# A change to a kernel

A Trainium2 kernel in raw Bass. Each change is traced through the code before it is run; then its result is given, and at the end why.

## The inputs

From the reference program:

~~~python
kernel_name = 'mk_flamingo_gated_d4_seqx_r8_7a48c4'
~~~

The reference program's inputs, by name, type and shape:

~~~text
x: float32 [8, 128, 128]
ctx_1024: float32 [8, 77, 128]
mask_Bx1xS2_ik0: int32 [8, 1, 77]
mask_Bx1xSxS2_ik1: int32 [8, 1, 128, 77]
g_xattn: float32 [4]
g_ffn: float32 [4]
L0_xattn_Wu: float32 [128, 32]
L0_xattn_Wv: float32 [128, 32]
L0_ffn_gate_w: float32 [8, 128]
L0_ffn_wg: float32 [8, 128, 176]
L0_ffn_wu: float32 [8, 128, 176]
L0_ffn_wd: float32 [8, 176, 128]
L0_ffn_swg: float32 [128, 352]
L0_ffn_swu: float32 [128, 352]
L0_ffn_swd: float32 [352, 128]
L1_xattn_Wq: float32 [128, 128]
L1_xattn_bq: float32 [128]
L1_ffn_ln_g: float32 [128]
L1_ffn_ln_b: float32 [128]
L1_ffn_router_w: float32 [128, 8]
L1_ffn_up_W: float32 [8, 128, 512]
L1_ffn_up_b: float32 [8, 512]
L1_ffn_down_W: float32 [8, 512, 128]
L1_ffn_down_b: float32 [8, 128]
L1_ffn_spec0_W: float32 [2, 512, 512]
L1_ffn_spec0_b: float32 [2, 512]
L1_ffn_ln0_g: float32 [2, 512]
L1_ffn_ln0_b: float32 [2, 512]
L1_ffn_spec1a_W: float32 [2, 512, 256]
L1_ffn_spec1a_b: float32 [2, 256]
L1_ffn_spec1b_W: float32 [2, 256, 512]
L1_ffn_spec1b_b: float32 [2, 512]
L1_ffn_ln1_g: float32 [2, 512]
L1_ffn_ln1_b: float32 [2, 512]
L1_ffn_spec2_W: float32 [2, 512, 512]
L1_ffn_spec2_b: float32 [2, 512]
L2_xattn_W: float32 [128, 256]
L2_xattn_b: float32 [128]
L2_ffn_w_gate: float32 [352, 128]
L2_ffn_w_up: float32 [352, 128]
L2_ffn_w_down: float32 [128, 352]
L3_xattn_Wq: float32 [8, 8]
L3_xattn_Wk: float32 [8, 8]
L3_xattn_Wv: float32 [8, 8]
L3_xattn_Wo: float32 [128, 128]
L3_xattn_bo: float32 [128]
L3_ffn_router_w: float32 [128, 8]
L3_ffn_router_b: float32 [8]
L3_ffn_w1: float32 [8, 128, 512]
L3_ffn_b1: float32 [8, 512]
L3_ffn_w2: float32 [8, 512, 128]
L3_ffn_b2: float32 [8, 128]
~~~

## The kernel

This version passes the check below. Parts that the changes do not touch are left out, as marked.

~~~python
import numpy as np
import concourse.bass as bass
from concourse import mybir
from contextlib import ExitStack
B, S, D = 8, 128, 128
T = B * S
KC = 77
NH, DK = 16, 8
R0 = 32
E = 8
HALF = 512
TH = HALF // S
# ... lines 13 to 23 left out
HELD = ("o_copy", "o_sum", "o_turn", "o_up", "o_scale", "z_copy", "z_low", "z_turn", "x_last", "x_gate", "y_copy", "y_back", "y_sum", "y_stats", "y_scale", "x_turn", "x_copy", "q_up", "q_copy",
# ... lines 25 to 33 left out
def plan():
# ... lines 35 to 76 left out
    scores = [dict(kind="scores")]
# ... lines 78 to 85 left out
    before = {0: strips(0), 1: strips(E0P), 3: strips(E0P + E) + strips(E0P + E + 1) + strips(E0P + E + 2) + strips(E0P + E + 3)}
    x = [(0, 0), (0, 1)] + [(p, h) for h in range(2) for p in range(1, E0P)]
    chain = lambda *kinds: [dict(kind=k) for k in kinds]
    for n in range(len(x) + 2):
# ... lines 90 to 93 left out
        if n == 0:
            r = route(0)
            order[0] += a[0:2] + chain("x_last") + a[2:3] + chain("x_gate") + r[0:10] + a[3:4] + more
# ... lines 97 to 100 left out
        elif n == E0P + 2:
            order[0] += weave(a, b, c) + chain("y_copy")
        elif n == E0P + 3:
            u = weave(a, b, c)
            order[0] += u[:3] + chain("y_back") + u[3:6] + chain("y_sum") + u[6:8] + chain("y_stats") + u[8:]
        elif n == E0P + 4:
            u = weave(a, b, c)
            order[0] += u[:4] + chain("y_scale") + u[4:8] + chain("x_turn", "x_copy") + u[8:]
        elif n == E0P + 5:
            u = weave(a, b, c)
            order[0] += u[:2] + chain("q_up", "q_copy") + u[2:]
# ... lines 112 to 142 left out
    o += u[0:3] + chain("late_scale") + u[3:4] + chain("late_stats", "late_norm") + s[0:2] + second + s[2:3] + scores
# ... lines 144 to 149 left out
        elif e % 4 == 2:
            new = strips(E0P + e + 1)
        elif e % 4 == 3:
            new = strips(E0P + e + 1, ("up", "down"))
        else:
            new = strips(E0P + e + 1)
        if e % 4 == 2 and e + 2 < E:
            new = new + strips(E0P + e + 2, ("inner",))
        if e % 4 == 0:
            o += weave(s[3:] if e == 0 else spec("spec0", 0, TH), up(e, 1), new[:4])
            k = route(1) if e == 0 else []
            o += k[0:1]
            u, k = dealt(weave(spec("spec0", 1, TH), spec("turn", 0, 4, buf=2, hi="act"), new[4:]), k[1:], 2)
            o += u
            u, k = dealt(nxt[:1] + weave(spec("turn", 1, 4, buf=3, hi="act"), down(e, 0), nxt[1:2]), k, 1)
            o += u + k
            o += weave(nxt[2:], down(e, 1))
        elif e % 4 == 1:
            o += weave(spec("spec1a", 0, 2, buf=2, hi="act"), up(e, 1), new[:3])
            o += weave(spec("spec1b", 0, TH), spec("spec1a", 1, 2, buf=3, hi="act"), new[3:])
            o += weave(spec("spec1b", 1, TH), spec("turn", 0, 4, buf=2, hi="act"), nxt[:2])
            o += nxt[2:3] + weave(down(e, 0), spec("turn", 1, 4, buf=3, hi="act"))
            o += weave(nxt[3:], down(e, 1))
        elif e % 4 == 2:
            o += weave(spec("spec2", 0, 4, buf=2, hi="act"), up(e, 1), new[:2])
            o += weave(spec("spec2", 1, 4, buf=3, hi="act"), down(e, 0), new[2:])
            o += weave(nxt, down(e, 1))
        else:
            o += weave(up(e, 1), new)
            o += down(e, 0)
            o += weave(nxt, down(e, 1))
    spread_out = []
    for s in order[1]:
        spread_out.append(s)
        if s["kind"] == "down" and s["e"] >= 2:
            spread_out += wq[:2]
            wq = wq[2:]
    order[1] = spread_out + wq
    x = [(e, h) for h in range(2) for e in range(3)] + [(e, h) for e in range(3, E) for h in range(2)]
    def up3(n):
        a = group("up", 3, *x[n], 4, buf=n % 4)
        for m in a:
            m["hi"] = "act" if m["i"] % 2 == 0 or n in (0, 3, 4) else "dve"
        return a
    def down3(n):
        g = group("down", 3, *x[n], 4, buf=n % 4)
        return g[:3] + [piece("spread", 3, *x[n], 0)] + g[3:] if n >= 2 else g
# ... lines 197 to 205 stand in the diff
    a, r = dealt(up3(4), r, 2)
    b = up3(5)
    o += a + r + b[0:4] + turned + down3(2)
    for n in range(6, len(x) + 2):
        a = up3(n) if n < len(x) else []
        c = down3(n - 3) if n < 9 else down3(n - 2)
        if n == 9:
            c = down3(6) + c
        k = (n + 3) // 2
        o += weave(a, c, strips(E0P + E + k) if n % 2 and k < E else strips(E0P + E + 4) if n == 6 else [])
    for layer in (1, 3):
        order[layer] = with_weighing(order[layer])
    spread_done = {}
    n = dict(spread=0, weigh=0, job=0, act=0, dve=0, hid=0, down=0, norm=0, strip=0, add=0)
    readers, slot_add = [], [0, 0]
    for layer in (0, 1, 3):
        for s in before[layer] + order[layer]:
            k = s["kind"]
            s["job"] = n["job"]
            if k == "split":
                n["strip"] += 1
                s["strip"] = n["strip"]
                s["area"]["ready"] = n["strip"]
                if "first" not in s["area"]:
                    s["area"]["first"] = n["strip"]
            elif k == "gate_up":
                n["act"] += 1
                n["dve"] += 1
                readers += [("act", n["act"]), ("dve", n["dve"])]
            elif k == "turn0":
                n["hid"] += 1
                readers.append(("split", n["hid"]))
            elif k in ("up", "spec1a", "spec2", "turn"):
                n["act"] += 1
                n["hid"] += 1
                readers.append(("split", n["hid"]))
            elif k in ("spec0", "spec1b"):
                n["dve"] += 1
                n["norm"] += 1
                readers.append(("dve", n["dve"]))
            elif k in ("wgt", "spread"):
                n["act"] += 1
                readers.append(("act", n["act"]))
                if k == "spread":
                    n["spread"] += 1
                    s["d"] = n["spread"]
                    spread_done[s["d"]] = n["act"]
# ... lines 253 to 270 left out
def program(nc, a, out):
# ... lines 272 to 274 left out
    BEFORE, ORDER, READERS, AREAS = plan()
    NRING = len(RING)
    LAST0, LAST1, LAST3 = ORDER[0][-1], ORDER[1][-1], ORDER[3][-1]
# ... lines 278 to 289 left out
        layer, e = (1, u - E0P) if u < E0P + E else (3, u - E0P - E)
# ... lines 291 to 305 left out
    def hidden_ready(unit, h, kinds, i):
        return max(s["hid"] for layer in ORDER for s in ORDER[layer]
                   if s["kind"] in kinds and s["unit"] == unit and s["h"] == h and s["i"] == i)
    ctx = ExitStack()
    with ctx:
# ... lines 311 to 422 left out
        PS = [ctx.enter_context(nc.psum_tensor(f"PS{i}", [128, HALF], fp32)) for i in range(8)]
# ... lines 424 to 433 left out
        xth_ready, xtl_ready = sem("xth_ready"), sem("xtl_ready")
# ... lines 435 to 443 left out
        pt_full, pt_act, pt_dve, o_full, o_done = sem("pt_full"), sem("pt_act"), sem("pt_dve"), sem("o_full"), sem("o_done")
# ... lines 445 to 466 left out
        for first in (0, B):
# ... lines 468 to 478 left out
        def unit_used(eng, unit):
            if unit < E0P:
                eng.wait_ge(y0_full, 2)
            else:
                eng.wait_ge(down_full, max(s["down"] for layer in (1, 3) for s in ORDER[layer]
# ... lines 484 to 487 left out
        def ring_bank(layer, j):
            return PS[RING[(j - ORDER[layer][0]["job"]) % NRING]]
# ... lines 490 to 555 left out
        def _(pool):
# ... lines 557 to 577 left out
            def rstd(*steps):
                for k in steps:
                    h = NORM_HALF[k]
                    c = slice(TH * h, TH * h + TH)
# ... lines 582 to 592 left out
            def mixture(layer):
                for s in ORDER[layer]:
                    if s["kind"] == "split":
                        low_part(s)
                    elif s["kind"] in ("spec0", "spec1b"):
                        i = TH * s["h"] + s["i"]
                        pool.wait_ge(tvar_ready, s["norm"])
                        g.tensor_tensor(RSTD[:, i:i + 1], VE[:, i:i + 1], MHALF[:, 0:1], ALU.pow).then_inc(trstd_ready, 1)
                    elif s["kind"] == "weigh" and 0 < s["e"] < E - 1:
                        d = s["d"]
                        pool.wait_ge(down_free, d)
                        y = XT[:, s["h"] * HALF:(s["h"] + 1) * HALF]
                        if s["add"] > 1:
                            pool.wait_ge(y_added, s["add"] - 1)
                        g.tensor_tensor(y, y, YW[:, (d % 2) * HALF:(d % 2 + 1) * HALF], ALU.add).then_inc(y_added, 1)
# ... lines 608 to 631 left out
            mixture(0)
# ... lines 633 to 638 left out
            for k in range(4):
# ... lines 640 to 643 left out
                c = slice(k * F1, (k + 1) * F1)
# ... lines 645 to 650 left out
            mixture(1)
# ... lines 652 to 669 left out
            mixture(3)
        @block.scalar
        def _(act):
# ... lines 673 to 690 left out
            def turned(k, split=False, affine=False, halves=range(2), bank=None):
                for h in halves:
                    full = PS[6 + h] if bank is None else bank
                    act.wait_ge(xnt_full, 2 * k + h + 1)
                    c = slice(h * HALF, (h + 1) * HALF)
                    for d, ready in ((XT[:, c], xt_ready), (XTh[:, c], xth_ready))[0:1 + split]:
# ... lines 697 to 708 left out
            def mixture(n, layer):
                for s_ in ORDER[layer]:
                    kind = s_["kind"]
                    if kind in ("split", "quantise", "scores", "down", "down0", "spec0", "spec1b", "weigh") or kind in HELD:
                        if kind == "o_copy":
                            heads_turned(1)
                        elif kind == "o_scale":
                            scaled(8, 1, X, XN)
                        elif kind == "z_copy":
# ... lines 718 to 753 left out
                    elif kind == "gate_up":
                        act.wait_ge(ring_full, j + 1)
                        k = s_["dve"] - 1
                        if k >= 4:
                            act.wait_ge(dve_freed, k - 3)
                        s.activation(G[:, k % 4, 0:2 * I0], bank[:, 0:2 * I0], ACT.Silu).then_inc(act_freed, 1)
                    elif kind == "turn0":
                        act.wait_ge(ring_full, j + 1)
                        rows = 128 if i < 2 else 2 * I0 - 256
                        copy(HID[s_["buf"]][0][0:rows, i * HALF:(i + 1) * HALF], bank[0:rows, :]).then_inc(act_high, 1)
                    else:
                        act.wait_ge(ring_full, j + 1)
                        scale = 1.0
                        if layer == 3:
                            func, bias = ACT.Relu, FB3[:, 4 * e + i:4 * e + i + 1]
                        elif kind == "up":
                            func, bias = ACT.Gelu, UB1[:, 4 * e + i:4 * e + i + 1]
                        elif kind == "spec1a":
                            func, bias = ACT.Gelu, SB1[:, 2 * (e // 4) + i:2 * (e // 4) + i + 1]
                        elif kind == "spec2":
                            func, bias = ACT.Gelu, SB1[:, 4 + 4 * (e // 4) + i:5 + 4 * (e // 4) + i]
                        else:
                            at = 8 * (e % 4) + 4 * (e // 4) + i
                            func = ACT.Gelu if e % 4 == 0 else ACT.Identity
                            scale, bias = LG1[:, at:at + 1], LB1[:, at:at + 1]
                        if s_["hi"] == "act":
                            s.activation(HID[s_["buf"]][0][:, i * HALF:(i + 1) * HALF], bank[:, :], func,
                                         bias=bias, scale=scale)
                        s.activation(bank[:, :], bank[:, :], func, bias=bias, scale=scale).then_inc(act_freed, 1)
            def attention(first, scale):
                g0 = first * NG
                for i in range(B * NG + BACK_LAG - 1):
                    b = first + (i - VALUE_LAG - NG) // NG
                    if b >= first and (i - VALUE_LAG) % NG == 0:
                        act.wait_ge(o_full, b + 1)
                        c = slice((b % 2) * HALF, (b % 2 + 1) * HALF)
                        copy(OT[:, c], PS[6 + b % 2][:, :]).then_inc(ot_ready, 1)
                    g = g0 + i - EVAC_LAG
                    if g0 <= g < g0 + B * NG and g % NG != NG - 1:
                        act.wait_ge(pt_full, g + 1)
                        copy(PT[:, (g % 4) * HALF:(g % 4 + 1) * HALF], PS[3 + g % 2][0:KC, :]).then_inc(pt_act, 1)
                    g = g0 + i
                    if i < B * NG:
                        act.wait_ge(sub_done, g + 1)
                        if i >= 4:
                            act.wait_ge(pt_full, g - 3)
                        s.activation(group(PB, g), group(SUB, g), ACT.Exp, scale=scale).then_inc(exp_done, 1)
                    if first and i == 26:
# ... lines 802 to 808 stand in the diff
                    if not first and i == 6:
                        scaled(2, 1, X, XN)
                    if not first and i == TH * NG + WEIGH_LAG - 2 + 2:
                        scaled(3, 0, X, XN)
                    if not first and i == TH * NG + WEIGH_LAG - 2 + 8:
                        scaled(4, 0, XN, XM)
                    if not first and i in (4, 5, 7, 9):
                        bias_row((4, 5, 7, 9).index(i))
                    if not first and i == 8:
                        turned(2, halves=(1,), bank=PS[5])
                    if not first and i == 10:
                        queries(1, PS[5])
                    if not first and 11 <= i < 11 + len(BEFORE[1]):
                        high_part(BEFORE[1][i - 11])
                    if not first and i == B * NG + 1:
                        turned(3, split=True, affine=True, halves=(0,), bank=PS[5])
            def bias_row(k):
                act.wait_ge(in_rows, 16 * len(ROWS))
                act.wait_ge(rowr_zero, 1)
                c = slice(k * F1, (k + 1) * F1)
                copy(ROWr[0:1, c], ROW[0:1, c])
                copy(ROWr[32:33, c], ROW[32:33, c]).then_inc(row_high, 1)
            def heads_turned(h, bank=PS[5]):
                act.wait_ge(ont_full, h + 1)
                copy(ONT[:, h * HALF:(h + 1) * HALF], bank[:, :]).then_inc(ont_ready, 1)
            for i in range(2):
                act.wait_ge(ctxt_full, i + 1)
                copy(CT[:, i * 4 * KC:(i + 1) * 4 * KC], PS[4 + i][:, 0:4 * KC]).then_inc(ct_ready, 1)
            scaled(0, 0, X, XN)
            act.wait_ge(in_first, 16 * len(FIRST))
            s.activation(TG[:, :], GB[:, :], ACT.Tanh).then_inc(tg_ready, 1)
            scaled(0, 1, X, XN)
            turned(0, halves=(0,))
            for i in range(2):
                act.wait_ge(a0_up, i + 1)
                copy(VP0[:, i * 4 * KC:(i + 1) * 4 * KC], PS[2 + i][0:R0, 0:4 * KC]).then_inc(a0_upc, 1)
            turned(0, halves=(1,))
            for s_ in BEFORE[0]:
                high_part(s_)
            for i in range(2):
                act.wait_ge(a0_up, i + 3)
                copy(U0T[:, i * HALF:(i + 1) * HALF], PS[i][0:R0, :]).then_inc(a0_upc, 1)
            for i in range(2):
                act.wait_ge(a0_sub, i + 1)
                c = slice(i * 4 * KC, (i + 1) * 4 * KC)
                s.activation(PB[:, c], SUB[:, c], ACT.Exp, scale=float(R0) ** -0.5).then_inc(a0_exp, 1)
            for i in range(2):
                act.wait_ge(a0_pt, i + 1)
# ... lines 857 to 863 left out
            mixture(0, 0)
            y0_out(1)
            attention(0, float(DK) ** -0.5)
            mixture(1, 1)
# ... lines 868 to 914 left out
            mixture(2, 3)
        @block.vector
        def _(dve):
# ... lines 918 to 932 left out
            def variances(n, h):
# ... lines 934 to 937 left out
                c = slice(TH * h, TH * h + TH)
# ... lines 939 to 949 left out
            def low_of_xt(n, halves=range(2)):
                for h in halves:
                    dve.wait_ge(xth_ready, 2 * n + h + 1)
                    c = slice(h * HALF, (h + 1) * HALF)
# ... lines 954 to 956 left out
            def route(n, layer, k):
# ... lines 958 to 982 left out
                elif k < 16:
                    pick, m = divmod(k - 4, 7)
                    scores = 7 if pick else (9 if layer == 3 else 2)
                    if m == 0:
                        now(v.tensor_reduce(RM[:, 0, :], rt3(scores), AX.X, ALU.max))
                    elif m == 1:
                        now(v.tensor_tensor(rt3(3), rt3(scores), per_token(RM, 0), ALU.is_equal))
# ... lines 990 to 995 left out
                    elif m == 5:
                        now(v.scalar_tensor_tensor(rt(7), rt(5), -1.0e30, rt(scores), ALU.mult, ALU.add))
# ... lines 998 to 1021 left out
            def mixture(n, layer):
                late = []
                def weigh(s):
# ... lines 1025 to 1027 left out
                    at = slice((d % 2) * HALF, (d % 2 + 1) * HALF)
# ... lines 1029 to 1055 left out
                for s in ORDER[layer]:
# ... lines 1057 to 1065 left out
                    elif kind == "gate_up":
# ... lines 1067 to 1076 left out
                        for at, width, w in parts:
                            c = slice(at, at + width)
# ... lines 1079 to 1103 left out
                    elif kind == "o_sum":
                        projection_added(1)
                        stats(8, 1, X)
                    elif kind == "z_low":
                        low_of_xt(n, (1,))
                    elif kind == "x_last":
                        low_of_xt(0, (1,))
                    elif kind == "y_sum":
                        y0_summed(0, PS[4])
                    elif kind == "y_stats":
                        stats(2, 0, X)
                    elif kind == "late_stats":
                        dve.wait_ge(xn_ready, TH * (NORM_STEP[3, 1] + 1))
                        stats(4, 1, XN)
                    elif kind == "late_norm":
                        now(stream_plus_norm(1))
                    for m in ready:
                        tile_scale(m)
            def stream(h):
                return X[:, TH * h:TH * h + TH, :].rearrange("p b d -> p (b d)")
            def y0_summed(h, bank):
                dve.wait_ge(y_turned, h + 1)
                now(v.tensor_tensor(stream(h), bank[:, :], stream(h), ALU.add))
            def second_half_normed(i):
                if i == 2:
                    y0_summed(1, PS[5])
                elif i == 3:
                    moments(1, X)
                elif i == 4:
                    variances(2, 1)
            def summed(n):
                def arrive(h):
                    dve.wait_ge(y_turned, 2 * n + h + 1)
                    now(v.tensor_tensor(stream(h), PS[6 + h][:, :], stream(h), ALU.add))
                return arrive
            def gated(full, bank, gain):
                def arrive(h):
                    dve.wait_ge(full, h + 1)
                    now(v.scalar_tensor_tensor(stream(h), PS[bank + h][:, :], gain, stream(h), ALU.mult, ALU.add))
                return arrive
            def projection_added(h):
                dve.wait_ge(bias_added, h + 1)
                dve.wait_ge(wo_full, h + 1)
                now(v.scalar_tensor_tensor(stream(h), PS[5][:, :], tg(3), stream(h), ALU.mult, ALU.add))
            def projected_half(i):
                if i == 29:
                    projection_added(0)
                elif i == 30:
# ... lines 1152 to 1158 stand in the diff
                return v.scalar_tensor_tensor(stream(h), xn, tg(5), stream(h), ALU.mult, ALU.add)
            def first_half_normed(i):
                if i == 1:
                    moments(0, X)
                elif i == 2:
                    variances(3, 0)
                elif i == 6:
                    dve.wait_ge(xn_ready, TH * (NORM_STEP[3, 0] + 1))
                    moments(0, XN)
                elif i == 7:
                    variances(4, 0)
                elif i == 10:
                    step(stream_plus_norm(0))
            def attention(first, layer):
                g0 = first * NG
                def bank(g):
                    return PS[SCORE_BANK[first][g - g0]][:, 0:GH * KC].rearrange("p (h k) -> p h k", h=GH)
                def peak(g):
                    dve.wait_ge(s_full, g + 1)
                    v.tensor_reduce(MX[:, (g % 4) * GH:(g % 4 + 1) * GH], bank(g), AX.X, ALU.max).then_inc(max_done, 1)
                def below(g):
                    dve.wait_ge(max_done, g + 1)
                    if g - g0 >= 4:
                        dve.wait_ge(exp_done, g - 3)
                    top = MX[:, (g % 4) * GH:(g % 4 + 1) * GH].rearrange("p (h o) -> p h o", o=1)
                    v.tensor_tensor(group(SUB, g).rearrange("p (h k) -> p h k", h=GH), bank(g),
                                    top.to_broadcast([128, GH, KC]), ALU.subtract).then_inc(sub_done, 1)
                def evacuate(g):
                    dve.wait_ge(pt_full, g + 1)
                    v.tensor_copy(PT[:, (g % 4) * HALF:(g % 4 + 1) * HALF], PS[3 + g % 2][0:KC, :]).then_inc(pt_dve, 1)
                def weighted(b):
                    if b > first:
                        dve.wait_ge(o_done, b)
                    dve.wait_ge(back_full, b + 1)
                    o = PS[6 + b % 2][:, :].rearrange("p (h d) -> p h d", h=NH)
                    now(v.reciprocal(RC[:, :], o[:, :, DK]))
                    t = b - first
                    rc = RC[:, :].rearrange("p (h o) -> p h o", o=1).to_broadcast([128, NH, DK])
                    if layer == 1:
                        now(v.scalar_tensor_tensor(o[:, :, 0:DK], o[:, :, 0:DK], ANY[:, t:t + 1], rc, ALU.mult, ALU.mult))
                        y = X[:, t, :].rearrange("p (h d) -> p h d", h=NH)
                        v.tensor_tensor(y, o[:, :, 0:DK], y, ALU.add).then_inc(o_done, 1)
                        dve.wait_ge(o_done, b + 1)
                    else:
                        v.tensor_tensor(ON[:, t * D:(t + 1) * D].rearrange("p (h d) -> p h d", h=NH), o[:, :, 0:DK],
                                        rc, ALU.mult).then_inc(o_done, 1)
                for i in range(B * NG + WEIGH_LAG):
# ... lines 1206 to 1224 left out
            def quantise_step(k, src, n, parts=128, scratch=None):
                nb = n // QB
                p = slice(0, parts)
# ... lines 1228 to 1249 left out
            def scaled_back(dst, n, parts=128, scratch=None):
                nb = n // QB
                p = slice(0, parts)
# ... lines 1253 to 1314 left out
            mixture(0, 0)
            attention(0, 1)
            stats(3, 1, X)
            mixture(1, 1)
# ... lines 1319 to 1347 left out
                    down_added(p - 1)
                    dve.wait_ge(f2_t, 2 * p)
                scaled_back(HQ, 2 * I2).then_inc(f2_q, 1)
                dve.wait_ge(f2_q, p + 1)
            stats(7, 0, X)
            down_added(B // 2 - 1)
            stats(7, 1, X)
            attention(B, 3)
            mixture(2, 3)
            for h in range(2):
                dve.wait_ge(y_turned, 4 + h + 1)
                v.tensor_tensor(stream(h), PS[6 + h][:, :], stream(h), ALU.add).then_inc(x_done, 1)
        @block.tensor
        def _(pe):
            t_ = nc.tensor
            def mm(o, l, r, start=True, stop=True):
                return t_.matmul(o, l, r, start=start, stop=stop)
            def mm3(o, l, r, start, stop):
                mm(o, l[0], r[0], start, False)
                mm(o, l[0], r[1], False, False)
                return mm(o, l[1], r[0], False, stop)
            def keep_clock(n, bank=PS[5]):
                for _ in range(n):
                    mm(bank[:, :], identb[:, :], MB1[:, 0:HALF])
            def turn(k, src, ready, halves=range(2), bank=None):
                for h in halves:
                    full = PS[6 + h] if bank is None else bank
                    for t in range(TH):
                        i = TH * h + t
                        ready(i)
                        last = t_.transpose(full[:, t * S:(t + 1) * S], src(i), ident[:, :])
                    last.then_inc(xnt_full, 1)
            def y0_back(h, bank):
                pe.wait_ge(y0_copied, h + 1)
                for t in range(TH):
                    at = h * HALF + t * S
                    last = t_.transpose(bank[:, t * D:(t + 1) * D], XT[:, at:at + S], ident[:, :])
                last.then_inc(y_turned, 1)
            def queries(h, bank):
                pe.wait_ge(in_small, SMALL_IN)
                pe.wait_ge(xt_ready, 4 + h + 1)
                mm(bank[:, :], WQ1[:, :], XT[:, h * HALF:(h + 1) * HALF]).then_inc(q_full, 1)
            def normed(n, buf):
                return lambda i: buf[:, i, :], lambda i: pe.wait_ge(xn_ready, TH * NORM_STEP[n, i // TH] + i % TH + 1)
            def logits(n, w, k, bank=PS[4]):
                for t in range(B):
                    if t % TH == 0:
# ... lines 1395 to 1401 stand in the diff
                        pe.wait_ge(*reader(j - NRING))
                    elif RING[j - start] < 6:
                        if layer == 3:
                            pe.wait_ge(sub_done, 2 * B * NG)
                    else:
                        if layer == 0:
                            pe.wait_ge(xth_ready, first_xtl + 1)
# ... lines 1409 to 1418 stand in the diff
                        elif kind == "z_turn":
                            turn(7, *normed(8, XN), halves=(1,), bank=PS[5])
                        elif kind == "x_last":
                            turn(1, *normed(1, XN), halves=(1,), bank=PS[5])
                        elif kind == "x_gate":
                            logits(0, GW0[:, :], 1)
                        elif kind == "y_back":
                            y0_back(0, PS[4])
                        elif kind == "x_turn":
                            turn(2, *normed(2, XN), halves=(0,), bank=PS[4])
                        elif kind == "q_up":
                            queries(0, PS[4])
                        continue
                    if kind == "second":
                        turn(3, *normed(4, XM), halves=(1,), bank=PS[5])
                        continue
                    if kind == "scores":
                        if layer == 1:
                            logits(n, RW1[:, :], 3)
                        else:
                            pe.wait_ge(xth_ready, first_xtl + 2)
                            logits(n, RW3[:, :], 7, PS[5])
                        continue
                    e, h, i, j, u = s["e"], s["h"], s["i"], s["job"], s["unit"]
                    x = (XTh[:, h * HALF:(h + 1) * HALF], XTl[:, h * HALF:(h + 1) * HALF])
                    def cols(pair, c0, n, p=128):
                        return tuple(m[0:p, c0:c0 + n] for m in pair)
                    def use(kind):
                        r = area_of(u, kind)
                        if i == 0:
                            pe.wait_ge(lo_done, r["ready"])
                        return r
                    if kind == "gate_up":
                        if i == 0:
                            pe.wait_ge(xtl_ready, first_xtl + h + 1)
                        xt = cols(x, i * S, S)
                        for m, name in enumerate(("gate", "up")):
                            w = weights(use(name), 0, 2 * I0)
                            mm3(ring(j + m)[:, 0:2 * I0], xt, w, True, True).then_inc(ring_full, 1)
                    elif kind == "turn0":
                        rows = 128 if i < 2 else 2 * I0 - 256
                        if i == 0:
                            pe.wait_ge(dve_freed, max(m["dve"] for m in ORDER[0] if m["kind"] == "gate_up"
                                                      and m["e"] == e and m["h"] == h))
                        o = ring(j)
                        for t in range(TH):
                            at = t * 2 * I0 + i * 128
# ... lines 1466 to 1478 left out
                    elif kind == "up":
                        w = weights(use("up"), i * 128, (i + 1) * 128)
                        pe.wait_ge(xtl_ready, first_xtl + h + 1)
# ... lines 1482 to 1492 left out
                    elif kind in ("spec0", "spec1b"):
# ... lines 1494 to 1502 left out
                        for f in range(nf):
                            if e == 0 and h == 0 and i == 0 and f == nf - 1:
                                keep_clock(7, PS[4])
# ... lines 1506 to 1510 left out
                    elif kind == "turn":
                        if i == 0:
                            pe.wait_ge(dve_freed, max(m["dve"] for m in ORDER[1] if m["kind"] in ("spec0", "spec1b")
# ... lines 1514 to 1519 left out
                    elif kind == "wgt":
                        o = ring(j)
                        if h == 0:
                            if layer == 3:
                                keep_clock(5, o)
# ... lines 1525 to 1528 left out
                    elif kind == "spread":
                        o = ring(j)
                        if e == 0 and h == 0:
                            if layer == 3:
                                keep_clock(8, o)
# ... lines 1534 to 1558 left out
            def attention(first, mb):
# ... lines 1560 to 1562 left out
                def products(g):
# ... lines 1564 to 1572 left out
                    r = slice((g % NG) * GH * DK, (g % NG + 1) * GH * DK)
# ... lines 1574 to 1578 left out
                def scores(i):
                    some = (i,) if not paired(first, i) else (i, i + 1) if i % 2 == 0 else ()
                    if first and 26 <= i < 29:
                        pe.wait_ge(sub_done, g0 + SCORE_AFTER[first][i] + 1)
                        keep_clock(1, PS[SCORE_BANK[first][i]])
# ... lines 1584 to 1592 left out
                    if g - g0 >= 2:
                        pe.wait_ge(*copied_out(g - 2))
                    for m in range(GH):
                        last = t_.transpose(PS[3 + g % 2][0:KC, m * S:(m + 1) * S],
                                            group(PB, g)[:, m * KC:(m + 1) * KC], ident[:, :])
                    last.then_inc(pt_full, 1)
                def values(g):
                    b, t = g // NG, g // NG - first
                    pe.wait_ge(*copied_out(g))
                    if g % NG == 0 and t >= 2:
                        pe.wait_ge(o_done, b - 1)
                    tokens = slice((g % NG) * S, (g % NG + 1) * S)
                    for m in range(GH):
                        h = (g % NG) * GH + m
                        c = slice(h * (DK + 1), (h + 1) * (DK + 1))
                        at = (g % 4) * HALF + m * S
                        last = mm(PS[6 + b % 2][m * DV:m * DV + DK + 1, tokens], V1[:, t, c], PT[:, at:at + S])
                    if g % NG == NG - 1:
                        last.then_inc(o_full, 1)
                def values_back(b):
                    pe.wait_ge(ot_ready, b + 1)
                    for k in range(NG):
                        at = (b % 2) * HALF + k * S
                        last = t_.transpose(PS[6 + b % 2][:, k * GH * DV:(k + 1) * GH * DV], OT[:, at:at + S], ident[:, :])
                    last.then_inc(back_full, 1)
                for i in range(B * NG + BACK_LAG):
                    if not first:
                        second_half(i)
                    if i < B * NG:
                        scores(i)
                    if i < TURN_LAG:
                        keep_clock(3, PS[7])
                    if not first and i in IDLE:
                        pe.wait_ge(sub_done, g0 + B * NG - 3)
                        keep_clock(IDLE[i], PS[SCORE_BANK[first][B * NG - 4]])
                    for k in due(i, TURN_LAG):
                        transposes(g0 + k)
                    for k in due(i, VALUE_LAG):
                        values(g0 + k)
                    b = first + (i - BACK_LAG) // NG
                    if b >= first and (i - BACK_LAG) % NG == NG - 1:
                        values_back(b)
                    if first:
                        first_half(i)
            def first_half(i):
                if i == 25:
                    pe.wait_ge(sub_done, B * NG + PAIRS[B])
# ... lines 1640 to 1652 stand in the diff
                elif i == 9:
                    turn(2, *normed(2, XN), halves=(1,), bank=PS[5])
                elif i == 12:
                    queries(1, PS[5])
                elif i == B * NG + 3:
                    turn(3, *normed(4, XM), halves=(0,), bank=PS[5])
            def heads_turned(h, bank=PS[5]):
                pe.wait_ge(o_done, B + TH * (h + 1))
                for t in range(TH):
                    b = TH * h + t
                    last = t_.transpose(bank[:, t * S:(t + 1) * S], ON[:, b * D:(b + 1) * D], ident[:, :])
                last.then_inc(ont_full, 1)
            def projected(h):
                out3 = lambda t: PS[5][:, t * D:(t + 1) * D]
                pe.wait_ge(ont_ready, h + 1)
                for t in range(TH):
                    b = TH * h + t
                    last = mm(out3(t), ONT[:, b * S:(b + 1) * S], WO3[:, :])
                last.then_inc(wo_full, 1)
            pe.wait_ge(pool_const, 6)
            pe.wait_ge(in_ctx, 16)
            for b in range(B):
                last = t_.transpose(PS[4 + b // 4][:, (b % 4) * KC:(b % 4 + 1) * KC], CTX[:, b, :], ident[0:KC, 0:KC])
                if b % 4 == 3:
                    last.then_inc(ctxt_full, 1)
            for i in range(2):
                turn(0, *normed(0, XN), halves=(i,))
                pe.wait_ge(ct_ready, i + 1)
                if i == 0:
                    pe.wait_ge(in_first, 16 * len(FIRST))
                mm(PS[2 + i][0:R0, 0:4 * KC], Wv[:, :], CT[:, i * 4 * KC:(i + 1) * 4 * KC]).then_inc(a0_up, 1)
            for i in range(2):
                pe.wait_ge(xt_ready, i + 1)
                mm(PS[i][0:R0, :], Wu[:, :], XT[:, i * HALF:(i + 1) * HALF]).then_inc(a0_up, 1)
            pe.wait_ge(const_copied, 2)
            pe.wait_ge(a0_upc, 2)
            keep_clock(2, PS[2])
            pe.wait_ge(a0_upc, 4)
            for b in range(B):
                last = mm(PS[4 + b // 4][:, (b % 4) * KC:(b % 4 + 1) * KC], U0T[:, b * S:(b + 1) * S], VP0[:, b * KC:(b + 1) * KC])
                if b % 4 == 3:
                    last.then_inc(a0_s, 1)
            keep_clock(4, PS[2])
            for b in range(B):
                pe.wait_ge(a0_exp, b // 4 + 1)
                last = t_.transpose(PS[6 + b // 4][0:KC, (b % 4) * S:(b % 4 + 1) * S], PB[:, b * KC:(b + 1) * KC], ident[:, :])
                if b % 4 == 3:
                    last.then_inc(a0_pt, 1)
            keep_clock(1, PS[2])
# ... lines 1702 to 1706 left out
            keep_clock(12)
            turn(1, *normed(1, XN), halves=(0,))
            keep_clock(7)
            mixture(0, 0, 0)
            pe.wait_ge(v1_ready, 1)
            attention(0, MB1)
            mixture(1, 1, 2)
# ... lines 1714 to 1736 left out
            keep_clock(7)
# ... lines 1738 to 1740 left out
            keep_clock(2)
            stream_part(0)
            keep_clock(6)
# ... lines 1744 to 1757 left out
                    t_.transpose(PS[2 + m][:, c * 128:c * 128 + k], W2R[0:k, m, c, :], ident[0:k, 0:k])
            wd = W2R[:, 2, :, :].rearrange("p c k -> p (c k)")
            for c in range(3):
                k = min(128, I2 - 128 * c)
                last = t_.transpose(PS[4][0:k, c * D:(c + 1) * D], wd[:, c * 128:c * 128 + k], ident[:, :])
            last.then_inc(wq_full, 1)
            quantised = lambda i: XQ[:, i * D:(i + 1) * D], lambda i: pe.wait_ge(xq_ready, i // TH + 1)
            pe.wait_ge(xn_ready, 6 * B + TH)
            keep_clock(14)
            turn(5, *quantised, halves=(0,))
            pe.wait_ge(wq_copied, 1)
            def up2(p):
                if p % 2 == 0:
                    pe.wait_ge(xt_ready, 10 + p // 2 + 1)
                for t in (2 * p, 2 * p + 1):
                    m = 2 * (t % 2)
                    if p >= 1:
                        pe.wait_ge(f2_used, t - 1)
                    mm(PS[m][:, 0:I2], XT[:, t * S:(t + 1) * S], W2Q[:, 0:I2])
                    mm(PS[m + 1][:, 0:I2], XT[:, t * S:(t + 1) * S], W2Q[:, I2:2 * I2]).then_inc(f2_up, 1)
            up2(0)
            turn(5, *quantised, halves=(1,))
            for p in range(B // 2):
                if p + 1 < B // 2:
                    up2(p + 1)
                if p == 0:
                    pe.wait_ge(xt_ready, 12)
                keep_clock((12, 12, 14, 18)[p])
                pe.wait_ge(f2_q, p + 1)
                for t in (2 * p, 2 * p + 1):
                    for c in range(3):
                        k = min(128, I2 - 128 * c)
                        last = t_.transpose(PS[4 + t % 2][0:k, c * S:(c + 1) * S],
                                            HQ[:, (t % 2) * I2 + c * 128:(t % 2) * I2 + c * 128 + k], ident[:, :])
                    last.then_inc(f2_t, 1)
                for t in (2 * p, 2 * p + 1):
                    pe.wait_ge(f2_tc, t + 1)
                    for c in range(3):
                        k = min(128, I2 - 128 * c)
                        at = 3 * S * (t % 2) + c * S
                        last = mm(PS[6 + t % 2][:, 0:D], HQT[0:k, at:at + S], W2Q[0:k, 2 * I2 + c * D:2 * I2 + (c + 1) * D], c == 0, c == 2)
                    last.then_inc(f2_down, 1)
            keep_clock(16)
            pe.wait_ge(f2_added, B)
            turn(6, *normed(7, XN))
            for i in range(2):
                pe.wait_ge(xt_ready, 12 + i + 1)
                mm(PS[i][:, :], BD3[:, 0, :], XT[:, i * HALF:(i + 1) * HALF]).then_inc(q_full, 1)
# ... lines 1806 to 1812 stand in the diff
NG = NH // GH
NORM_STEP = {(n, h): 2 * n + h for n in range(9) for h in range(2)}
# ... lines 1815 to 1823 stand in the diff
DV = 32
def layouts(x):
    c = np.ascontiguousarray
    cols = lambda m: c(np.moveaxis(m.reshape(m.shape[0], -1, 128), 2, 0).reshape(128, -1))
    own = ["x", "ctx_1024", "mask_Bx1xS2_ik0", "mask_Bx1xSxS2_ik1", "g_xattn", "g_ffn", "L0_xattn_Wu", "L0_xattn_Wv",
           "L0_ffn_wg", "L0_ffn_wu", "L0_ffn_wd", "L0_ffn_swg", "L0_ffn_swu", "L0_ffn_swd",
           "L1_ffn_router_w", "L1_ffn_up_W", "L1_ffn_down_W", "L1_ffn_spec0_W", "L1_ffn_spec1a_W",
           "L1_ffn_spec1b_W", "L1_ffn_spec2_W", "L2_ffn_w_gate", "L2_ffn_w_up", "L2_ffn_w_down",
           "L3_ffn_router_w", "L3_ffn_router_b", "L3_ffn_w1", "L3_ffn_w2"]
    r = {n: c(x[n]) for n in own}
    r["L0_gate_T"] = c(x["L0_ffn_gate_w"].T)
    r["L1_Wq_T"] = c(x["L1_xattn_Wq"].T)
    r["L1_bq_col"] = c(x["L1_xattn_bq"].reshape(128, 1))
    r["L1_ln_g_col"] = c(x["L1_ffn_ln_g"].reshape(128, 1))
    r["L1_ln_b_col"] = c(x["L1_ffn_ln_b"].reshape(128, 1))
    for n in ("up_b", "spec1a_b", "spec2_b", "ln0_g", "ln0_b", "ln1_g", "ln1_b"):
        r[f"L1_{n}_cols"] = cols(x[f"L1_ffn_{n}"])
    r["L1_spec0_b_row"] = c(x["L1_ffn_spec0_b"].reshape(1, -1))
    r["L1_spec1b_b_row"] = c(x["L1_ffn_spec1b_b"].reshape(1, -1))
    w = x["L2_xattn_W"]
    r["L2_W_T"] = c(np.concatenate([w[:, 0:D].T, w[:, D:].T], axis=1))
    r["L2_b_row"] = c(x["L2_xattn_b"].reshape(1, -1))
    r["L3_WqkvT_heads"] = c(np.tile(np.concatenate([x[f"L3_xattn_W{k}"].T for k in "qkv"], axis=1), (NH, 1)))
    r["L3_Wo_T"] = c(x["L3_xattn_Wo"].T)
    r["L3_bo_row"] = c(x["L3_xattn_bo"].reshape(1, -1))
    r["L1_down_b_T"] = c(x["L1_ffn_down_b"].T)
    r["L3_b2_T"] = c(x["L3_ffn_b2"].T)
    r["L3_b1_cols"] = cols(x["L3_ffn_b1"])
    return r
def kernel(**inputs):
    import concourse.bacc as bacc
    from concourse.bass_utils import run_bass_kernel_spmd
    nc = bacc.Bacc("TRN2", target_bir_lowering=False, num_devices=1)
    arrays, handles = {}, {}
    for name, m in layouts({k: np.asarray(v) for k, v in inputs.items()}).items():
        arrays[f"in_{name}"] = m
        handles[name] = nc.dram_tensor(f"in_{name}", m.shape, mybir.dt.from_np(m.dtype), kind="ExternalInput").ap()
    out = nc.dram_tensor("out", (B, S, D), mybir.dt.float32, kind="ExternalOutput").ap()
    program(nc, handles, out)
    r = run_bass_kernel_spmd(nc, [arrays], core_ids=[0])
    return r.results[0]["out"]
~~~

## The check

Each version is built for the chip and then run in the instruction-level simulator with its race detector on. The run must end, and the outputs must be finite and agree with the reference within bounds. A version can fail by a data race, a semaphore race, a deadlock, NaN or inf, wrong values, a read of memory that it has not written, or a refusal by the build. The simulator fills memory that was never written with NaN and refuses most reads of bytes that still belong to an earlier tile.

## Change 1, to the kernel above

~~~diff
--- before.py
+++ after.py
@@ -197,9 +197,8 @@
     o, r = order[3], route(3)
     turned = [piece("wgt", 3, 0, k, 0) for k in range(2)] + [piece("spread", 3, *x[n], 0) for n in range(2)]
     u, v, w, d = up3(0), up3(1), up3(2), down3(0)
-    o += u[0:2] + chain("o_copy", "o_sum") + u[2:3] + chain("o_turn") + u[3:4] + chain("o_up") + v[0:1]
-    o += chain("o_scale") + v[1:2] + chain("z_copy", "z_low") + v[2:4] + r[0:1] + w[0:3] + chain("z_turn")
-    o += d[0:2] + scores + w[3:4] + r[1:2] + d[2:4]
+    o += chain("o_turn", "o_copy") + u[0:1] + chain("o_up", "o_sum") + u[1:3] + chain("o_scale") + u[3:4] + chain("z_copy", "z_low")
+    o += v[0:3] + r[0:1] + v[3:4] + w[0:1] + chain("z_turn") + d[0:2] + scores + w[1:2] + r[1:2] + w[2:4] + d[2:4]
     u, v = up3(3), down3(1)
     a, r = dealt(weave(u, v), r[2:], 2)
     o += a
@@ -802,7 +801,7 @@
                         heads_turned(0)
                     if first and i == 31:
                         scaled(8, 0, X, XN)
-                    if first and i == B * NG + 1:
+                    if first and i == B * NG + 5:
                         turned(7, split=True, halves=(0,), bank=PS[5])
                     if first and 2 <= i < 2 + len(BEFORE[3]):
                         high_part(BEFORE[3][i - 2])
@@ -1152,7 +1151,7 @@
                     moments(0, X)
                 elif i == 31:
                     variances(8, 0)
-                elif i == B * NG + 2:
+                elif i == B * NG + 8:
                     low_of_xt(2, (0,))
             def stream_plus_norm(h):
                 xn = XN[:, TH * h:TH * h + TH, :].rearrange("p b d -> p (b d)")
@@ -1395,7 +1394,7 @@
                         pe.wait_ge(xt_ready, 2 * k + t // TH + 1)
                     last = mm(bank[:, t * E:(t + 1) * E], XT[:, t * S:(t + 1) * S], w)
                 last.then_inc(logit_full, 1)
-            def mixture(n, layer, first_xtl, part=slice(None)):
+            def mixture(n, layer, first_xtl):
                 start = ORDER[layer][0]["job"]
                 def ring(j):
                     if j >= start + NRING:
@@ -1409,10 +1408,11 @@
                         else:
                             pe.wait_ge(o_done, (B if layer == 1 else 2 * B) + RING[j - start] - 7)
                     return ring_bank(layer, j)
-                for s in ORDER[layer][part]:
+                for s in ORDER[layer]:
                     kind = s["kind"]
                     if kind in ("split", "quantise", "route", "weigh") or kind in HELD:
                         if kind == "o_turn":
+                            pe.wait_ge(xth_ready, first_xtl + 1)
                             heads_turned(1)
                         elif kind == "o_up":
                             projected(1)
@@ -1640,13 +1640,11 @@
                     heads_turned(0)
                 elif i == 28:
                     projected(0)
-                elif i == B * NG + 1:
+                elif i == B * NG + 3:
                     turn(7, *normed(8, XN), halves=(0,), bank=PS[5])
-                elif i in (B * NG + 2, B * NG + 3):
+                elif i in FILL:
                     pe.wait_ge(sub_done, 2 * B * NG)
-                    keep_clock(2, PS[1])
-                elif i in DRAIN:
-                    mixture(2, 3, 4, DRAIN[i])
+                    keep_clock(FILL[i], PS[1])
             def second_half(i):
                 if i == 1:
                     y0_back(1, PS[5])
@@ -1806,7 +1804,7 @@
             pe.wait_ge(v3_ready, 2)
             pe.wait_ge(q_ready, 4)
             attention(B, MB3)
-            mixture(2, 3, 4, slice(DRAIN_END, None))
+            mixture(2, 3, 4)
             pe.wait_ge(act_freed, LAST3["act"])
             turn_back(2)
 GH = 4
@@ -1815,9 +1813,8 @@
 NORM_STEP.update({(3, 0): 6, (4, 0): 7, (3, 1): 8, (4, 1): 9})
 NORM_HALF = {k: h for (n, h), k in NORM_STEP.items()}
 PAIRS = {0: 14, B: 22}
-DRAIN = {B * NG + 4: slice(0, 1), B * NG + 5: slice(1, 2)}
-DRAIN_END = 2
 IDLE = {B * NG + 1: 6, B * NG + 2: 5, B * NG + 6: 3}
+FILL = {B * NG + 1: 3, B * NG + 2: 3, B * NG + 4: 4, B * NG + 6: 4}
 def paired(first, i):
     return i < PAIRS[B] if first else PAIRS[0] <= i < B * NG
 TURN_LAG, EVAC_LAG, VALUE_LAG, BACK_LAG, WEIGH_LAG = 3, 3, 5, 7, 9
~~~

### Trace

1. The hunks in order.
 - `plan`: the head of layer 3's list. `o_turn, o_copy` now come first, then u0, `o_up, o_sum`, u1, u2, `o_scale`, u3, `z_copy, z_low`, v0-v2, r0, v3, w0, `z_turn`, d0, d1, scores, w1, r1, w2, w3, d2, d3.
 - Scalar `attention`: `turned(7, halves=(0,), bank=PS[5])` moves from i = B*NG+1 to B*NG+5.
 - Vector: `low_of_xt(2, (0,))` moves from B*NG+2 to B*NG+8.
 - Tensor `mixture`: the `part` argument goes, and `o_turn` gains `pe.wait_ge(xth_ready, first_xtl + 1)`.
 - Tensor `first_half`: `turn(7, ...)` moves to B*NG+3. Fillers on PS[1] follow `FILL`. The early mixture pieces under `DRAIN` go.
 - The final call becomes `mixture(2, 3, 4)`. The constants `DRAIN` and `DRAIN_END` give way to `FILL`.

2. Are the new trip numbers reached? NG = 16//4 = 4, so B*NG = 32.
 - Tensor loops over `range(B * NG + BACK_LAG)`, i = 0..38. The turn is at 35 and the FILL keys are 33, 34, 36, 38. All are inside, and 35 is not a FILL key, so the `elif` hides no filler.
 - Scalar loops over `range(B * NG + BACK_LAG - 1)`, i = 0..37, and the new trip is 37, the last.
 - Vector loops over `range(B * NG + WEIGH_LAG)`, i = 0..40, and the new trip is 40, again the last. The call of `projected_half` is in left-out lines. Nothing printed limits it below 40.

3. Can the tail of attention deadlock?
 - Tensor i=35 waits on `xn_ready` from `scaled(8, 0)`, Scalar i=31, which follows `variances(8, 0)` at Vector i=31. That follows `projection_added(0)` at i=29, fed by tensor `projected(0)` at i=28. All of these precede 35.
 - Scalar i=37 first takes b=15: `act.wait_ge(o_full, b + 1)`, 16. Its producer is `values(63)`, about tensor trip 36, after the turn at 35. Then `turned` waits `xnt_full` 15, already issued.
 - Vector i=40 waits `xth_ready` 2*2+0+1 = 5, from Scalar 37. `weighted(15)` is at i=39 and waits `back_full` 16, from tensor i=38, which needs `ot_ready` 16 from Scalar 37. Tensor trips up to 38 need nothing from Vector 39 or 40, so the chain has no cycle.

4. The fillers: `pe.wait_ge(sub_done, 2 * B * NG)`, 64, now comes first at tensor i=33, one trip earlier than before. Does `below(63)` need anything tensor issues from 33 on? It needs `s_full` 64 (scores at i=31) and `exp_done` 60. Exp of g=59 waits `pt_full` 56, and even g=63 waits only 60, from the transposes near trip 30. `weighted(13)` at Vector 31 needs `back_full` 14, from `values_back(13)` at tensor 30. The helper `due` is left out, but none of these reaches trip 33. After the wait the score banks have been read, so writing PS[1] collides with no Vector read. Ring writes to PS[1] later come from the same engine.

5. PS[5] as the list begins. Before, u0 and u1 waited on `xtl_ready` 5 ahead of `heads_turned(1)`. Now `o_turn` is first. Does anything still read PS[5]?
 - Its last writer is tensor `turn(7)` half 0, and its reader is Scalar `turned(7, split=True, halves=(0,))`, which writes XT and then XTh. The added wait on `xth_ready` 5 follows the second of those copies.
 - `low_of_xt(n, halves)` takes no bank, although its half may have been turned in PS[6] or PS[5]. Its body is left out. Its arguments cannot name the PSUM bank, and it waits only on XTh, so it is taken to read SBUF. This is the least visible point.
 - ON half 1 is covered by `pe.wait_ge(o_done, B + TH * (h + 1))`, 16.

6. Later tenants of PS[5]. `o_copy` waits `ont_full` 2 and raises `ont_ready` 2. `projected(1)` waits `ont_ready` 2, then overwrites. `o_sum` reads after `wo_full` 2. `z_turn` writes after `xn_ready` for step (8,1), which follows the sum through stats, rstd and `scaled(8, 1)`. `z_copy` reads, and `scores` waits `xth_ready` 6 before writing. The PSUM page of the Trainium skill says two engines on one bank and quadrant at once raise an error, so each handover needs such a wait, and each has one.

7. Could the new list order make the engines wait on each other?
 - Scalar: `o_copy` needs `o_turn`, which tensor issues first.
 - Vector: u0, then `o_sum`, needing tensor u0 and `o_up`. `o_up` needs Scalar `o_copy`, ahead of Scalar's u0. No cycle. `o_sum` has fewer pieces ahead of it than before (one instead of two).
 - Scalar `o_scale` after u2 needs `o_sum` and the GpSimd rstd. The rstd call is left out, but its inputs now arrive with fewer predecessors, and expert 0's strips are in `before[3]`.

8. `z_copy` on Scalar and `z_low` on Vector now stand after only u0-u3 (ring indices 0..3), while tensor must issue v0-v3 and w0 (index 8) before `z_turn`. Index 8 waits for the reader of 8-NRING, so NRING of at least 5 is needed. RING's length is left out. In the passing order, `z_copy` stood after indices 0..5 and `z_turn` after w2, index 10, so 10-NRING ≤ 5 was required too: the same bound. The version that passes therefore settles it, and index 8 waits at most for u3, which both engines finished before the blocked item.

9. After `z_turn`: d0 and d1 need the hidden parts of u0 and u1, made before `z_low`. `scores` needs `xth_ready` 6 from `z_copy`, which `z_turn` has released. r0 stood ahead of `z_turn` before as well.

10. `start = ORDER[layer][0]["job"]` now reads a HELD item. `s["job"] = n["job"]` runs for every item, before the branches. HELD items append no reader, and reader indices are jobs, so the value equals u0's job, and `RING[j - start]` starts at 0. The act, dve and hid counts are rebuilt from the list, so waits keep pace.

11. Ring banks at the start: banks below 6 wait `sub_done` 64, and banks 6 and 7 wait `o_done` 15 and 16. PS[3] and PS[4] copy-outs precede `values` through `copied_out`. Since the pieces now start only after the attention loop, these hold more strongly than with `DRAIN`.

12. The riskiest new access is the transpose of ON into PS[5] ahead of every ring piece. It is closed by the added `xth_ready` wait together with `o_done` 16. The ring/`z_turn` dependency keeps the bound it had. The forecast is a pass, with the left-out bodies of `low_of_xt` and the Vector loop as what remains open.

Verdict before the run: it passes the check (chance of passing: 86 in 100).

### Result

The version passed the check. It also gave the right result on a Trainium2 chip.

## Why change 1 passed

A near version failed with a data race:

~~~text
PsumBankConflict: PSUM bank conflict (core 0): PE WRITE(PS5) and the earlier Activation READ(PS5) both use PSUM bank 5, partitions 0-31, and nothing orders them: the earlier instruction is Activation instruction #679 and engine PE is only synchronized with Activation instructions through #677.
Prior Instruction I-1968 : ACT Activation out=[dt.float32r@XTh_set:[[1024, 128], [1, 512]]] in=[dt.float32@PS5_set:[[512, 128], [1, 512]], 0, 1, 0] func=ActivationFunctionType.Copy  update:S[xth_ready]++1
[cut]
~~~

From that version to this one:

~~~diff
--- before.py
+++ after.py
@@ -1413,4 +1413,5 @@
                     if kind in ("split", "quantise", "route", "weigh") or kind in HELD:
                         if kind == "o_turn":
+                            pe.wait_ge(xth_ready, first_xtl + 1)
                             heads_turned(1)
                         elif kind == "o_up":
~~~

The weak place is the first item of layer 3. `o_turn` calls `heads_turned(1)`, whose transposes write PS[5] before any ring piece runs. The last tenant of PS[5] is half 0 of `turn(7, ...)`, now at tensor trip 35. Scalar reads it at trip 37 through `turned(7, split=True, halves=(0,), bank=PS[5])`, into XT and then XTh.

Before the change, u0 and u1 stood ahead of `o_turn`, and their `pe.wait_ge(xtl_ready, first_xtl + h + 1)` (5) covered those reads, since `low_of_xt` itself waits on `xth_ready`. With `o_turn` first, only `o_done` 16 is left. It leads back through `back_full` and `ot_ready` to the OT copy that Scalar issues ahead of `turned` in trip 37, so it does not cover the later reads.

The near version lacks just the added `pe.wait_ge(xth_ready, first_xtl + 1)`. Its message names the pair: a PE write of PS5 against Activation #679, which reads PS5 into XTh and increments `xth_ready`, with PE synchronized only through #677. #677 is likely that OT copy. The added wait for 5 is met by #679's increment.

The deciding rule is the checker's, given in the message: accesses by two engines to one PSUM bank and partitions must be ordered. The Trainium skill's PSUM page states the same hazard per bank and quadrant.

The trace in hindsight. The forecast was right. Step 5 decided it: it saw that `o_turn` lost the `xtl_ready` 5 wait of u0 and u1, and that the new `xth_ready` wait follows the second copy out of PS[5]. Step 12 named the same access as the riskiest.

Recounted: trips 35, 37, 38 and 40, `xnt_full` 15, `back_full` 16, and the NRING bound of 5 in both orders.

Step 3's place for `weighted(15)`, step 5's reading of `low_of_xt`, step 7's rstd and step 8's NRING rested on left-out lines. The pass shows no deadlock or race from these in the simulator, and the chip run gave the right result.

To carry over. When a reorder puts a PSUM write ahead of work whose wait used to cover the bank's last reader, look for something that still orders the write after that reader, such as a wait that leads back to its own final increment, directly or through another engine; a semaphore that leads back only to an earlier instruction of the same engine is not enough.
